# A change to a kernel

A Trainium2 kernel in raw Bass. Each change is traced through the code before it is run; then its result is given, and at the end why.

## The inputs

The reference program's inputs, by name, type and shape:

~~~text
x: float32 [128, 32, 128]
cond_1024: float32 [128, 128]
L0_cond_Wm: float32 [128, 768]
L0_cond_bm: float32 [768]
L0_cond_Lam_re: float32 [32]
L0_cond_Lam_im: float32 [32]
L0_cond_B_re: float32 [32, 128]
L0_cond_B_im: float32 [32, 128]
L0_cond_C_re: float32 [128, 32]
L0_cond_C_im: float32 [128, 32]
L0_cond_D_diag: float32 [128]
L0_cond_log_step: float32 [32]
L0_cond_Wc: float32 [128, 256]
L0_cond_bc: float32 [256]
L0_cond_W1: float32 [128, 512]
L0_cond_b1: float32 [512]
L0_cond_W2: float32 [512, 128]
L0_cond_b2: float32 [128]
~~~

## The kernel

This version passes the check below. Parts that the changes do not touch are left out, as marked.

~~~python
from contextlib import ExitStack
import numpy as np
import concourse.bass as bass
from concourse import mybir
ALU = mybir.AluOpType
ACT = mybir.ActivationFunctionType
F32 = mybir.dt.float32
F32R = mybir.dt.float32r
I32 = mybir.dt.int32
STEPS = 4
PAIRS = STEPS // 2
LAST_PARTS = [slice(j, j + 1) for j in range(STEPS)]
RING = 3
# ... lines 14 to 26 left out
def conditioned_s5_block(nc, x, cond, Wm, bm, Lam_re, Lam_im, B_re, B_im, C_re, C_im, D_diag,
                         log_step, Wc, bc, W1, b1, W2, b2, out):
    NB, L, D = x.shape
    P = Lam_re.shape[0]
    FF = W1.shape[1]
    NC = L // STEPS
    NF = FF // D
    CW = STEPS * D
    R = 2 * P
    assert NB == D == 128 and P == 32 and CW == PSUM_COLUMNS and NF * D == FF
    with ExitStack() as ctx:
        def sb(name, shape, dt=F32):
            return ctx.enter_context(nc.sbuf_tensor(name, shape, dt))
        def bank(name):
            return ctx.enter_context(nc.psum_tensor(name, [128, PSUM_COLUMNS], F32))
        def sem(name):
            return ctx.enter_context(nc.semaphore(name))
        cond_sb = sb("cond_sb", [NB, D])
        condT = sb("condT", [D, NB])
        wmod = sb("wmod", [D, 8 * D])
        rows = sb("rows", [128, 9 * D])
        ones = sb("ones", [128, 128])
        ident = sb("ident", [128, 128])
        same_part = sb("same_part", [128, R])
# ... lines 51 to 56 stand in the diff
        w1_sb = sb("w1_sb", [D, FF])
        w1_hi = sb("w1_hi", [D, FF], F32R)
        w1_lo = sb("w1_lo", [D, FF], F32R)
        w2_sb = sb("w2_sb", [D, NF, D])
        b2_rows = sb("b2_rows", [64, D])
# ... lines 62 to 65 left out
        shift1T = sb("shift1T", [D, NB])
        gate_a = sb("gate_a", [NB, D])
        gate_d = sb("gate_d", [NB, D])
        d_rows = sb("d_rows", [NB, D])
        d_col = sb("d_col", [D, 1])
        d_diag = sb("d_diag", [D, D])
        scale1 = sb("scale1", [NB, D])
        shift1 = sb("shift1", [NB, D])
# ... lines 74 to 78 left out
        shift_ff = sb("shift_ff", [NB, D])
        scale2 = sb("scale2", [NB, D])
        shift2a = sb("shift2a", [NB, D])
        shift2 = sb("shift2", [NB, D])
        gate_ff = sb("gate_ff", [NB, D])
        lam_rows = sb("lam_rows", [1, 3, 4, P])
# ... lines 85 to 91 stand in the diff
        lam_bar = sb("lam_bar", [128, 2, 2])
        re_sq, im_sq, re_im = (sb(name, [128, 1]) for name in ("re_sq", "im_sq", "re_im"))
        first_sine = sb("first_sine", [1, 1])
        first_gelu = sb("first_gelu", [1, 1])
# ... lines 96 to 111 stand in the diff
        x_shifted = sb("x_shifted", [NB, RING, CW])
        skip_part = sb("skip_part", [NB, RING, CW])
        skip = sb("skip", [NB, RING, CW])
        uT = sb("uT", [D, RING, STEPS, NB])
        z = sb("z", [2 * R, NC, PAIRS, NB])
# ... lines 117 to 123 left out
        h = sb("h", [D, 2, NF, CW])
        y2 = sb("y2", [NB, NC, CW])
        raw_stats = [sb(f"raw_stats{k}", [NB, NC, STEPS, 6]) for k in (1, 2)]
        mean_var = [sb(f"mean_var{k}", [NB, NC, STEPS, 2]) for k in (1, 2)]
        var_eps = [sb(f"var_eps{k}", [NB, NC, STEPS]) for k in (1, 2)]
        neg_mean = [sb(f"neg_mean{k}", [NB, NC, STEPS]) for k in (1, 2)]
        rstd = [sb(f"rstd{k}", [NB, NC, STEPS]) for k in (1, 2)]
        norm_bias = [sb(f"norm_bias{k}", [NB, NC, STEPS]) for k in (1, 2)]
        minus_half = sb("minus_half", [NB, STEPS])
        p_t1, p_t2 = bank("p_t1"), bank("p_t2")
# ... lines 134 to 136 left out
        p_h = [bank("p_h0"), bank("p_h1")]
        p_y = [bank("p_y0"), bank("p_y1")]
        last_banks = [p_y[(NC - 1) % 2], p_c, p_t1, p_b]
        x_landed = [sem(f"x_landed{c}") for c in range(NC)]
        log_step_landed, lam_landed, b_landed, c_landed = (sem("log_step_landed"), sem("lam_landed"), sem("b_landed"),
                                                           sem("c_landed"))
        cond_landed, wmod_a_landed, wmod_landed = sem("cond_landed"), sem("wmod_a_landed"), sem("wmod_landed")
        wc_landed, bm_landed, bc_landed, d_landed = sem("wc_landed"), sem("bm_landed"), sem("bc_landed"), sem("d_landed")
        w1_landed, w2_landed, b1_landed, b2_landed = (sem("w1_landed"), sem("w2_landed"), sem("b1_landed"),
                                                      sem("b2_landed"))
        const_chain, ident_ready = sem("const_chain"), sem("ident_ready")
        ones_ready, ones_r_ready, signs_ready = sem("ones_ready"), sem("ones_r_ready"), sem("signs_ready")
        rows_zeroed = sem("rows_zeroed")
# ... lines 150 to 156 stand in the diff
        bT_odd_zeroed, d_col_landed, d_diag_ready = sem("bT_odd_zeroed"), sem("d_col_landed"), sem("d_diag_ready")
# ... lines 158 to 165 stand in the diff
        modT_ready, skip_tables_ready = sem("modT_ready"), sem("skip_tables_ready")
        modulation2_ready, ff_tables_ready = sem("modulation2_ready"), sem("ff_tables_ready")
        w1_hi_ready, w1_split = sem("w1_hi_ready"), sem("w1_split")
        b2_hi_ready, b2_split_ready = sem("b2_hi_ready"), sem("b2_split_ready")
        raw_ready, stats_ready = [sem("raw1_ready"), sem("raw2_ready")], [sem("stats1_ready"), sem("stats2_ready")]
# ... lines 171 to 183 left out
        even, odd = slice(0, R), slice(R, 2 * R)
        direct_norm2 = [*range(EARLY), NC - 1]
        def over_steps(table):
            return table[:, :].unsqueeze(1).to_broadcast([128, STEPS, 128])
        def by_parity(ap):
            return ap.rearrange("p (k e d) -> p e k d", e=2, k=PAIRS)
        def steps(ap):
            return ap.rearrange("p (s d) -> p s d", s=STEPS)
        block = ctx.enter_context(nc.Block())
        @block.sync
        def _(sp):
            def load_x(c):
                sp.dma_start(x_sb[:, c, :], x[:, c * STEPS:(c + 1) * STEPS, :].rearrange("b s d -> b (s d)")) \
                  .then_inc(x_landed[c], 16)
            def load_lam(source, k, landed):
                sp.dma_start(lam_rows[:, k, :, :], source.rearrange("(o g p) -> o g p", o=1, g=1)
                             .broadcast_to([1, 4, P])).then_inc(landed, 16)
            load_lam(log_step, 2, log_step_landed)
            load_lam(Lam_im, 1, lam_landed)
# ... lines 203 to 217 stand in the diff
            for row in (0, 32):
                sp.dma_start(b2_rows[row:row + 1, :], b2.rearrange("(o n) -> o n", o=1)).then_inc(b2_landed, 16)
            for c in range(3, NC):
                load_x(c)
            for c in range(NC - 1):
                sp.wait_ge(y2_ready, c + 1)
                sp.dma_start(out[:, c * STEPS:(c + 1) * STEPS, :].rearrange("b s d -> b (s d)"), y2[:, c, :]) \
                  .then_inc(stored, 16)
            for k, part in enumerate(LAST_PARTS):
                sp.wait_ge(y2_ready, NC + k)
                at = slice((NC - 1) * STEPS + part.start, (NC - 1) * STEPS + part.stop)
                sp.dma_start(out[:, at, :].rearrange("b s d -> b (s d)"),
                             y2[:, NC - 1, part.start * D:part.stop * D]).then_inc(stored, 16)
            sp.wait_ge(stored, 16 * (NC - 1 + len(LAST_PARTS)))
        @block.gpsimd
        def _(pool):
            count = {"const": 0}
            def const_link(ins):
                count["const"] += 1
                ins.then_inc(const_chain, 1)
                pool.wait_ge(const_chain, count["const"])
            def mark(table, offsets):
# ... lines 240 to 269 left out
            def scale_skip(c):
                s = c % RING
                pool.wait_ge(n1_ready, STEPS * (c + 1))
# ... lines 273 to 276 left out
            def add_skip(c):
# ... lines 278 to 282 left out
                pool.tensor_tensor(skip[:, s, :], skip_part[:, s, :], x_shifted[:, s, :], ALU.add) \
                    .then_inc(skip_ready, 1)
            def carry_matrices():
                def link(ins, count):
                    ins.then_inc(carry_chain, 1)
                    pool.wait_ge(carry_chain, count)
                by_row = [128, 2, R]
                re, im = lam_bar[:, 0, 0:1], lam_bar[:, 1, 0:1]
                pool.wait_ge(lam_bar_ready, 2)
                pool.tensor_tensor(re_sq[:, :], re, re, ALU.mult)
                pool.tensor_tensor(im_sq[:, :], im, im, ALU.mult)
# ... lines 294 to 300 stand in the diff
                                        lam_bar[:, 1, :].unsqueeze(2).to_broadcast(by_row), ALU.mult), 3)
                pool.tensor_tensor(carry[:, :, :], carry_part[:, :, :], carry_part2[:, :, :], ALU.add) \
                    .then_inc(carry_ready, 1)
            def second_scale():
                pool.wait_ge(ff_tables_ready, 1)
                pool.tensor_tensor(scale2[:, :], scale_c[:, :], scale_ff[:, :], ALU.mult).then_inc(modulation2_ready, 1)
            def second_shift():
                pool.tensor_tensor(shift2a[:, :], shift_c[:, :], scale_ff[:, :], ALU.mult).then_inc(table_chain, 1)
                pool.wait_ge(table_chain, 1)
                pool.tensor_tensor(shift2[:, :], shift_ff[:, :], shift2a[:, :], ALU.add).then_inc(modulation2_ready, 1)
            def shift_w(c):
# ... lines 312 to 314 left out
                pool.tensor_tensor(steps(w[:, c % RING, :]), steps(w_part[:, c % RING, :]), over_steps(shift2), ALU.add) \
                    .then_inc(w_ready, 1)
            def skip_tables():
                pool.wait_ge(skip_parts_ready, 1)
                pool.tensor_tensor(gate_d[:, :], gate_a[:, :], d_rows[:, :], ALU.mult).then_inc(table_chain, 1)
                pool.wait_ge(table_chain, 2)
                pool.tensor_tensor(skip_shift[:, :], shift1[:, :], gate_d[:, :], ALU.mult).then_inc(skip_tables_ready, 1)
                pool.tensor_tensor(skip_scale[:, :], scale1[:, :], gate_d[:, :], ALU.mult).then_inc(skip_tables_ready, 1)
            const_link(pool.memset(ident[:, :], 0.0))
            mark(ident, [0]).then_inc(ident_ready, 1)
# ... lines 325 to 329 left out
            pool.memset(bT_odd[:, 0, :], 0.0).then_inc(bT_odd_zeroed, 1)
# ... lines 331 to 335 left out
            ins = pool.tensor_tensor(other_all[:, :], other_all[:, :], minus_sign[:, :].to_broadcast([128, R]), ALU.mult)
            ins.then_inc(other_ready, 1)
            pool.wait_ge(other_ready, 1)
            pool.affine_select(out=other_part[:, :], in_=other_all[:, :], compare_op=ALU.is_ge, fill=0.0,
                               base=-R, pattern=[[0, R]], channel_multiplier=1)
            pool.dma_start(b1_rows[:, :], b1.rearrange("(f d) -> f d", f=NF)).then_inc(b1_landed, 16)
            pool.memset(cT_pair[:, :], 0.0).then_inc(cT_zeroed, 1)
# ... lines 343 to 377 left out
        def _(dve):
            count = {"chain": 0}
            def note(ins):
                count["chain"] += 1
                return ins.then_inc(chain, 1)
            def link(ins):
                note(ins)
                dve.wait_ge(chain, count["chain"])
            cells = iter(range(128))
            def cell(width=1):
                at = [next(cells) for _ in range(width)]
                return small[:, at[0]:at[-1] + 1]
            def raw_stats_of(k, c, js=range(STEPS)):
# ... lines 391 to 398 left out
                if js[-1] == STEPS - 1:
                    ins.then_inc(raw_ready[k], 1)
            def mean_var_of(k, c):
                dve.wait_ge(raw_ready[k], c + 1)
                for j in range(STEPS):
                    ins = dve.bn_aggr(mean_var[k][:, c, j, :], raw_stats[k][:, c, j, :])
                ins.then_inc(stats_ready[k], 1)
            dve.memset(ones[:, :], 1.0).then_inc(ones_ready, 1)
            dve.memset(rows[:, :], 0.0).then_inc(rows_zeroed, 1)
# ... lines 408 to 418 stand in the diff
            dve.wait_ge(lam_in_psum, 1)
            link(dve.tensor_copy(lam[:, 2:3], p_t1[:, 2:3]))
            lam_re, lam_im, log_dt = (lam[:, k:k + 1] for k in range(3))
            clamped, shifted, whole, f1, f, power = (cell() for _ in range(6))
            f2, f4, s4, s2, s1, f_power = cell(), cell(), cell(4), cell(2), cell(), cell()
            note(dve.tensor_scalar(shifted, log_dt, LOG2E, ROUND, ALU.mult, ALU.add))
            link(dve.tensor_scalar(clamped, log_dt, EXP_FLOOR, None, ALU.max))
            link(dve.tensor_scalar(whole, shifted, ROUND, -126.0, ALU.subtract, ALU.max))
            link(dve.scalar_tensor_tensor(f1, whole, -LN2_HI, clamped, ALU.mult, ALU.add))
            note(dve.scalar_tensor_tensor(f, whole, -LN2_LO, f1, ALU.mult, ALU.add))
            link(dve.tensor_scalar(power.bitcast(I32), whole, 127.0, 2.0 ** 23, ALU.add, ALU.mult))
            note(dve.tensor_tensor(f2, f, f, ALU.mult))
            link(dve.scalar_tensor_tensor(s4, series_odd[:, :], f, series_even[:, :], ALU.mult, ALU.add))
            note(dve.scalar_tensor_tensor(s2, s4[:, 1::2], f2, s4[:, 0::2], ALU.mult, ALU.add))
            note(dve.tensor_tensor(f4, f2, f2, ALU.mult))
            note(dve.tensor_tensor(f_power, f, power, ALU.mult))
            raw_stats_of(0, 0, [0])
            dve.wait_ge(chain, count["chain"])
            note(dve.scalar_tensor_tensor(s1, s2[:, 1:2], f4, s2[:, 0:1], ALU.mult, ALU.add))
            dve.wait_ge(lam_in_psum, 2)
            note(dve.tensor_copy(lam[:, 0:2], p_t2[:, 0:2]))
            dt, theta, decay_log, sq_im, norm2, inv_norm2 = (cell() for _ in range(6))
            raw_stats_of(0, 0, [1])
            dve.wait_ge(chain, count["chain"])
            note(dve.scalar_tensor_tensor(dt, s1, f_power, power, ALU.mult, ALU.add))
            raw_stats_of(0, 0, [2])
            dve.wait_ge(chain, count["chain"])
# ... lines 446 to 449 left out
            dve.wait_ge(chain, count["chain"])
            rounds_s, rounds, a1, a2, a3 = (cell() for _ in range(5))
            shifted, whole, f1, f, power, power_m1 = (cell() for _ in range(6))
            f2, f4, s4, s2, s1, f_power = cell(), cell(), cell(4), cell(2), cell(), cell()
            decay, decay_m1, ratio_re, ratio_im = (cell() for _ in range(4))
            note(dve.tensor_scalar(rounds_s, theta, float(1 / (2 * np.pi)), ROUND, ALU.mult, ALU.add))
            link(dve.tensor_scalar(shifted, decay_log, LOG2E, ROUND, ALU.mult, ALU.add))
            note(dve.tensor_scalar(rounds, rounds_s, ROUND, None, ALU.subtract))
            link(dve.tensor_scalar(whole, shifted, ROUND, None, ALU.subtract))
            mean_var_of(0, 0)
            note(dve.scalar_tensor_tensor(a1, rounds, -TWO_PI_HI, theta, ALU.mult, ALU.add))
            link(dve.scalar_tensor_tensor(f1, whole, -LN2_HI, decay_log, ALU.mult, ALU.add))
            note(dve.scalar_tensor_tensor(a2, rounds, -TWO_PI_MID, a1, ALU.mult, ALU.add))
            link(dve.scalar_tensor_tensor(f, whole, -LN2_LO, f1, ALU.mult, ALU.add))
            note(dve.scalar_tensor_tensor(a3, rounds, -TWO_PI_LO, a2, ALU.mult, ALU.add))
            link(dve.tensor_scalar(power.bitcast(I32), whole, 127.0, 2.0 ** 23, ALU.add, ALU.mult))
            note(dve.tensor_scalar(angles[:, 0:1], a3, -PI_BELOW, PI_BELOW, ALU.max, ALU.min))
            link(dve.scalar_tensor_tensor(s4, series_odd[:, :], f, series_even[:, :], ALU.mult, ALU.add))
            dve.tensor_scalar(angles[:, 1:2], angles[:, 0:1], 0.5, None, ALU.mult).then_inc(angles_ready, 1)
            note(dve.scalar_tensor_tensor(norm2, lam_re, lam_re, sq_im, ALU.mult, ALU.add))
            link(dve.tensor_tensor(f2, f, f, ALU.mult))
            note(dve.tensor_tensor(f4, f2, f2, ALU.mult))
            note(dve.scalar_tensor_tensor(s2, s4[:, 1::2], f2, s4[:, 0::2], ALU.mult, ALU.add))
            note(dve.tensor_tensor(f_power, f, power, ALU.mult))
# ... lines 474 to 486 stand in the diff
            dve.tensor_tensor(lam_bar_im, decay, sin, ALU.mult).then_inc(lam_bar_ready, 1)
            dve.wait_ge(chain, count["chain"])
# ... lines 489 to 506 stand in the diff
                   .then_inc(w1_split, 1)
            def split_b2():
                dve.wait_ge(b2_hi_ready, 1)
                dve.tensor_tensor(b2_split[32:33, :], b2_rows[32:33, :], b2_hi[32:33, :].bitcast(F32), ALU.subtract) \
                   .then_inc(b2_split_ready, 1)
            def scale_input(c):
                dve.wait_ge(n_in_psum, c + 1)
                if c == 0:
                    dve.wait_ge(modT_ready, 1)
                if c >= RING:
                    dve.wait_ge(b_done, PAIRS * (c - RING) + 1)
                dve.tensor_tensor(uT[:, c % RING, :, :], steps(p_t1[:, :]), over_steps(scale1T), ALU.mult) \
                   .then_inc(uT_ready, 1)
            def state(c, k):
                if c == 0 and k == 0:
                    dve.wait_ge(shift_state_ready, 1)
                dve.wait_ge(b_done, PAIRS * c + k + 1)
                inputs = p_t2 if c == 0 and k == 0 else p_b
                dve.tensor_tensor(z[:, c, k, :], inputs[:, k * NB:(k + 1) * NB], shift_state[:, :], ALU.add) \
                   .then_inc(z_ready, 1)
            def gate_state(c):
                dve.wait_ge(c_done, c + 1 if c < EARLY else 2 * (c + 1) - EARLY)
                if c == 0:
                    dve.wait_ge(gate_a_ready, 1)
                outputs = p_c if c < EARLY else p_split
                dve.tensor_tensor(steps(outputs), steps(outputs), over_steps(gate_a), ALU.mult).then_inc(gated_ready, 1)
            def add_state(c):
# ... lines 534 to 537 left out
                if c < EARLY:
                    dve.tensor_tensor(y1[:, c, :], p_c[:, :], skipped, ALU.add).then_inc(y1_ready, 1)
                else:
                    dve.tensor_tensor(by_parity(y1[:, c, :]), p_split.rearrange("p (e k d) -> p e k d", e=2, k=PAIRS),
                                      by_parity(skipped), ALU.add).then_inc(y1_ready, 1)
# ... lines 543 to 549 left out
            def scale_direct_w(c):
# ... lines 551 to 556 left out
                for j in range(STEPS):
                    at = slice(j * D, (j + 1) * D)
                    ins = dve.scalar_tensor_tensor(w_part[:, s, at], y1[:, c, at], mean_var[1][:, c, j, 0:1],
                                                   scale2[:, :], ALU.subtract, ALU.mult)
                ins.then_inc(w_part_ready, 1)
            def shift_direct_w(c):
# ... lines 563 to 567 left out
                for j in range(STEPS):
                    at = slice(j * D, (j + 1) * D)
                    ins = dve.scalar_tensor_tensor(w[:, s, at], w_part[:, s, at], rstd[1][:, c, j:j + 1],
                                                   shift2[:, :], ALU.mult, ALU.add)
                ins.then_inc(w_ready, 1)
            def low_v(c):
                s = c % RING
                if c >= RING:
                    dve.wait_ge(w1_done, NF * (c - RING + 1))
# ... lines 577 to 579 left out
            def add_ff(c):
# ... lines 581 to 585 left out
                dve.tensor_tensor(y2[:, c, :], ff_bank[:, :], y1[:, c, :], ALU.add).then_inc(y2_ready, 1)
            def add_last_ff():
                c = NC - 1
                for k, part in enumerate(LAST_PARTS):
                    at, ff_bank = slice(part.start * D, part.stop * D), last_banks[k]
                    by_step = [128, part.stop - part.start, D]
                    dve.wait_ge(w2_done, NC + k)
                    dve.tensor_tensor(ff_bank[:, at].rearrange("p (s d) -> p s d", d=D),
                                      ff_bank[:, at].rearrange("p (s d) -> p s d", d=D),
                                      gate_ff[:, :].unsqueeze(1).to_broadcast(by_step), ALU.mult) \
                       .then_inc(gated_ff_ready, 1)
                    dve.wait_ge(gated_ff_ready, NC + k)
                    dve.tensor_tensor(y2[:, c, at], ff_bank[:, at], y1[:, c, at], ALU.add).then_inc(y2_ready, 1)
            def raw1(c):
                raw_stats_of(0, c)
            def mean1(c):
                mean_var_of(0, c)
            def raw2(c):
                raw_stats_of(1, c)
            def mean2(c):
# ... lines 606 to 618 stand in the diff
            mean2(0)
            scale_input(1)
            scale_direct_w(0)
            shift_direct_w(0)
            state(1, 0)
# ... lines 624 to 629 stand in the diff
            add_state(1)
            raw2(1)
            mean2(1)
            state(2, 0)
            scale_direct_w(1)
            shift_direct_w(1)
            state(2, 1)
# ... lines 637 to 645 left out
            state(3, 0)
# ... lines 647 to 674 left out
        def _(act):
# ... lines 676 to 679 left out
            def norm1(c):
                if c >= 4:
                    act.wait_ge(n_in_psum, c - 3)
                    act.wait_ge(skip_part_ready, c - 3)
                act.wait_ge(rstd_ready[0], c + 1)
                for j in range(STEPS):
                    at = slice(j * D, (j + 1) * D)
                    nc.scalar.activation(n1[:, c % 4, at], x_sb[:, c, at], ACT.Identity,
                                         bias=norm_bias[0][:, c, j:j + 1], scale=rstd[0][:, c, j:j + 1]) \
                      .then_inc(n1_ready, 1)
            def norm2(c):
# ... lines 691 to 693 left out
                for j in range(STEPS):
                    at = slice(j * D, (j + 1) * D)
                    ins = nc.scalar.activation(n2[:, c % RING, at], y1[:, c, at], ACT.Identity,
                                               bias=norm_bias[1][:, c, j:j + 1], scale=rstd[1][:, c, j:j + 1])
                ins.then_inc(n2_ready, 1)
            def high_v(c):
                act.wait_ge(w_in_psum, c + 1)
                if c >= RING:
                    act.wait_ge(w1_done, NF * (c - RING + 1))
                into = v_first[:, :] if c == 0 else v_hi[:, c % RING, :]
                nc.scalar.copy(into, p_t2[:, :]).then_inc(v_hi_ready, 1)
            def gelu(f, c):
                if f == 0 and c >= 2:
                    act.wait_ge(w2_done, c - 1)
                act.wait_ge(w1_done, NF * c + f + 1)
                nc.scalar.activation(h[:, c % 2, f, :], p_h[f % 2][:, :], ACT.Gelu_apprx_tanh,
                                     bias=b1_col[:, f:f + 1]).then_inc(h_ready, 1)
            act.wait_ge(ones_ready, 1)
            nc.scalar.activation(first_sine[:, :], ones[0:1, 0:1], ACT.Sin)
            act.wait_ge(condT_in_psum, 1)
            nc.scalar.copy(condT[:, :], p_b[:, 0:NB]).then_inc(condT_ready, 1)
# ... lines 715 to 762 stand in the diff
            norm1(3)
            gelu(2, 0)
            gelu(3, 0)
# ... lines 766 to 776 stand in the diff
                gelu(2, i)
                gelu(3, i)
                if i + 1 < NC:
                    high_v(i + 1)
        @block.tensor
        def _(pe):
            def turn(dst, src, k):
                return pe.transpose(dst, src, ident[0:k, 0:k])
            def warm(free_bank, times):
                for _ in range(times):
                    pe.matmul(free_bank[:, 0:D], ident[:, :], ident[:, :], start=True, stop=True)
            def modulation(dst, first, width, bias_landed):
                pe.matmul(dst, condT[:, :], wmod[:, first:first + width], start=True, stop=False)
                pe.wait_ge(bias_landed, 16)
                return pe.matmul(dst, ones[:, :], rows[:, first:first + width], start=False, stop=True)
            def modulation_by_feature(dst, first):
                pe.matmul(dst, wmod[:, first:first + D], condT[:, :], start=True, stop=False)
                pe.wait_ge(bm_landed, 16)
                return pe.matmul(dst, rows[:, first:first + D], ones[:, :], start=False, stop=True)
            def turn_n(c):
                if c >= 1:
                    pe.wait_ge(uT_ready, c)
                for j in range(STEPS):
                    pe.wait_ge(n1_ready, STEPS * c + j + 1)
                    last = turn(p_t1[:, j * D:(j + 1) * D], n1[:, c % 4, j * D:(j + 1) * D], NB)
                last.then_inc(n_in_psum, 1)
            def turn_w(c):
# ... lines 804 to 808 left out
                for j in range(STEPS):
                    last = turn(p_t2[:, j * D:(j + 1) * D], w[:, c % RING, j * D:(j + 1) * D], NB)
                last.then_inc(w_in_psum, 1)
            def carry_state(c, k, before, state_before):
# ... lines 813 to 829 stand in the diff
                    pe.matmul(inputs[:, at], bT[:, :], by_pair[:, k, 0, :], start=True, stop=False)
                    last = pe.matmul(inputs[:, at], odd_table, by_pair[:, k, 1, :], start=False, stop=first)
                    if first:
                        last.then_inc(b_done, 1)
                    elif k == 0:
                        carry_state(c, 0, z[:, c - 1, PAIRS - 1, :], PAIRS * c)
                if c >= 1:
# ... lines 837 to 843 stand in the diff
                pe.wait_ge(z_ready, PAIRS * (c + 1))
                if c == 0:
                    pe.wait_ge(cT_ready, 1)
                else:
                    pe.wait_ge(y1_ready, c)
                for k in range(PAIRS):
                    if c < EARLY:
                        last = pe.matmul(p_c[:, 2 * k * D:2 * (k + 1) * D], z[:, c, k, :], cT_pair[:, :],
                                         start=False, stop=(k == PAIRS - 1))
                    else:
                        for e, rows in enumerate((even, odd)):
                            at = slice((2 * e + k) * D, (2 * e + k + 1) * D)
                            table = cT_pair[rows, e * D:(e + 1) * D]
                            last = pe.matmul(p_split[:, at], z[rows, c, k, :], table, start=True, stop=True)
                            if k == PAIRS - 1:
                                last.then_inc(c_done, 1)
                if c < EARLY:
                    last.then_inc(c_done, 1)
            def early_skip_shift(c):
                if c == 0:
                    pe.wait_ge(d_diag_ready, 1)
                    pe.wait_ge(modT_ready, 1)
                else:
                    pe.wait_ge(y1_ready, c)
                for j in range(STEPS):
                    pe.matmul(p_c[:, j * D:(j + 1) * D], shift1T[:, :], d_diag[:, :], start=(j == 0), stop=False)
            def early_skip(c, js):
                for j in js:
                    pe.matmul(p_c[:, j * D:(j + 1) * D], uT[:, c, j, :], d_diag[:, :], start=False, stop=False)
            def hidden(f, c):
                if f == 0:
                    pe.wait_ge(v_hi_ready, c + 1)
                    if c == 0:
                        pe.wait_ge(w1_landed, 16)
# ... lines 878 to 880 left out
                if NF * c + f >= 2:
                    pe.wait_ge(h_ready, NF * c + f - 1)
# ... lines 883 to 894 left out
                pe.matmul(p_h[f % 2][:, :], w1_hi[:, tile], lo, start=False, stop=True).then_inc(w1_done, 1)
            def ff_bias(c):
                def matmul(ff_bank, part):
                    width = part.stop - part.start
                    pe.matmul(ff_bank[:, part.start * D:part.stop * D].rearrange("p (s d) -> p s d", d=D), ones_r[:, :],
                              b2_split[:, :].unsqueeze(1).to_broadcast([128, width, D]), start=True, stop=False)
                if c == 0:
                    pe.wait_ge(b2_split_ready, 1)
                    pe.wait_ge(cT_ready, 1)
                elif c == 1:
                    pe.wait_ge(skip_parts_ready, 1)
# ... lines 906 to 909 left out
                else:
                    pe.wait_ge(y1_ready, NC)
                    pe.wait_ge(uT_ready, NC)
                    pe.wait_ge(z_ready, PAIRS * NC)
                    for ff_bank, part in zip(last_banks, LAST_PARTS):
                        matmul(ff_bank, part)
            def feed_forward(f, c, js=range(STEPS)):
                if f == 0 and c == 0:
                    pe.wait_ge(w2_landed, 16)
                pe.wait_ge(h_ready, NF * c + f + 1)
                for j in js:
                    ff_bank = last_banks[j] if c == NC - 1 else p_y[c % 2]
                    ends = f == NF - 1 and (c == NC - 1 or j == STEPS - 1)
# ... lines 923 to 926 left out
            pe.wait_ge(ident_ready, 1)
            warm(p_c, 4)
            pe.wait_ge(cond_landed, 16)
            turn(p_b[:, 0:NB], cond_sb[:, :], NB).then_inc(condT_in_psum, 1)
            pe.wait_ge(ones_ready, 1)
            pe.wait_ge(log_step_landed, 16)
            pe.matmul(p_t1[:, 2:3], lam_rows[:, 2, :, :].rearrange("o g p -> o (g p)"), ones[0:1, 0:1],
# ... lines 934 to 936 left out
            for k in range(2):
                last = pe.matmul(p_t2[:, k:k + 1], lam_rows[:, k, :, :].rearrange("o g p -> o (g p)"),
                                 ones[0:1, 0:1], start=True, stop=True)
            last.then_inc(lam_in_psum, 1)
            warm(p_c, 2)
            pe.wait_ge(condT_ready, 1)
# ... lines 943 to 976 stand in the diff
            early_skip_shift(1)
            warm(p_y[0], 4)
            state_inputs(1)
            early_skip(1, range(STEPS))
# ... lines 981 to 986 left out
            state_inputs(2)
# ... lines 988 to 1049 left out
~~~

## The check

Each version is built for the chip and then run in the instruction-level simulator with its race detector on. The run must end, and the outputs must be finite and agree with the reference within bounds. A version can fail by a data race, a semaphore race, a deadlock, NaN or inf, wrong values, a read of memory that it has not written, or a refusal by the build. The simulator fills memory that was never written with NaN and refuses most reads of bytes that still belong to an earlier tile.

## Change 1, to the kernel above

~~~diff
--- before.py
+++ after.py
@@ -51,6 +51,8 @@
         other_part = sb("other_part", [128, R])
         other_all = sb("other_all", [128, R])
         same_turned = sb("same_turned", [R, R])
+        same_q = sb("same_q", [R, 2, R])
+        other_q = sb("other_q", [R, 2, R])
         other_turned = sb("other_turned", [R, R])
         b1_rows = sb("b1_rows", [NF, D])
         b1_col = sb("b1_col", [D, NF])
@@ -85,7 +87,7 @@
         lam = sb("lam", [128, 3])
         series_even = sb("series_even", [128, 4])
         series_odd = sb("series_odd", [128, 4])
-        sign = sb("sign", [128, 1])
+        c_q = sb("c_q", [128, 2])
         minus_sign = sb("minus_sign", [128, 1])
         c_sign = sb("c_sign", [128, 1])
         small = sb("small", [128, 128])
@@ -96,16 +98,14 @@
         angles = sb("angles", [128, 2])
         sines = sb("sines", [128, 2])
         b_parts = sb("b_parts", [R, D])
-        b_swapped = sb("b_swapped", [R, D])
-        b_bar_part = sb("b_bar_part", [R, D])
-        b_bar = sb("b_bar", [R, D])
         bT = sb("bT", [D, 2 * R])
         bT_odd = sb("bT_odd", [D, 2, R])
         shift_state = sb("shift_state", [2 * R, NB])
         carry_part = sb("carry_part", [128, 2, R])
         carry_part2 = sb("carry_part2", [128, 2, R])
         carry = sb("carry", [128, 2, R])
-        c_parts = sb("c_parts", [D, 4, P])
+        c_parts = sb("c_parts", [D, 2, P])
+        cT = sb("cT", [R, D])
         cT_pair = sb("cT_pair", [2 * R, 2 * D])
         x_sb = sb("x_sb", [NB, NC, CW])
         n1 = sb("n1", [NB, 4, CW])
@@ -150,7 +150,9 @@
         chain = sem("chain")
         lam_in_psum = sem("lam_in_psum")
         angles_ready, sines_ready = sem("angles_ready"), sem("sines_ready")
-        b_bar_ready, bT_in_psum, bT_ready = sem("b_bar_ready"), sem("bT_in_psum"), sem("bT_ready")
+        bT_plain_in_psum, bT_in_psum, bT_ready = sem("bT_plain_in_psum"), sem("bT_in_psum"), sem("bT_ready")
+        cT_plain_in_psum, cT_plain_ready = sem("cT_plain_in_psum"), sem("cT_plain_ready")
+        q_ready, q_tables_ready = sem("q_ready"), sem("q_tables_ready")
         shift_state_in_psum, shift_state_ready = sem("shift_state_in_psum"), sem("shift_state_ready")
         lam_bar_ready, carry_chain, carry_ready = sem("lam_bar_ready"), sem("carry_chain"), sem("carry_ready")
         other_ready, turned_ready = sem("other_ready"), sem("turned_ready")
@@ -158,8 +160,8 @@
         gate_a_ready, gate_ff_ready, skip_parts_ready = (sem("gate_a_ready"), sem("gate_ff_ready"),
                                                          sem("skip_parts_ready"))
         table_chain = sem("table_chain")
-        cT_zeroed, cT_in_psum, cT_ready, b1_col_ready = (sem("cT_zeroed"), sem("cT_in_psum"), sem("cT_ready"),
-                                                         sem("b1_col_ready"))
+        cT_zeroed, cT_in_psum, cT_ready, b1_in_psum = (sem("cT_zeroed"), sem("cT_in_psum"), sem("cT_ready"),
+                                                         sem("b1_in_psum"))
         condT_in_psum, condT_ready = sem("condT_in_psum"), sem("condT_ready")
         modT_in_psum, mod_a_in_psum = sem("modT_in_psum"), sem("mod_a_in_psum")
         mod_b_in_psum, mod_c_in_psum = sem("mod_b_in_psum"), sem("mod_c_in_psum")
@@ -203,15 +205,12 @@
             load_lam(Lam_re, 0, lam_landed)
             load_x(0)
             sp.dma_start(wmod[:, 2 * D:6 * D], Wm[:, 2 * D:6 * D]).then_inc(wmod_landed, 16)
-            for table, upper, lower in ((b_swapped, B_im, B_re), (b_parts, B_re, B_im)):
-                sp.dma_start(table[0:P, :], upper).then_inc(b_landed, 16)
-                sp.dma_start(table[P:R, :], lower).then_inc(b_landed, 16)
+            sp.dma_start(b_parts[0:P, :], B_re).then_inc(b_landed, 16)
+            sp.dma_start(b_parts[P:R, :], B_im).then_inc(b_landed, 16)
             load_x(1)
             sp.dma_start(wmod[:, 6 * D:8 * D], Wc).then_inc(wc_landed, 16)
-            sp.dma_start(c_parts[:, 0::2, :], C_re.rearrange("d (o p) -> d o p", o=1).broadcast_to([D, 2, P])) \
-              .then_inc(c_landed, 16)
-            sp.dma_start(c_parts[:, 1::2, :], C_im.rearrange("d (o p) -> d o p", o=1).broadcast_to([D, 2, P])) \
-              .then_inc(c_landed, 16)
+            sp.dma_start(c_parts[:, 0, :], C_re).then_inc(c_landed, 16)
+            sp.dma_start(c_parts[:, 1, :], C_im).then_inc(c_landed, 16)
             load_x(2)
             sp.dma_start(w1_sb[:, :], W1).then_inc(w1_landed, 16)
             sp.dma_start(w2_sb[:, :, :], W2.rearrange("(f k) d -> k f d", k=D)).then_inc(w2_landed, 16)
@@ -294,7 +293,6 @@
                 link(pool.tensor_tensor(re_im[:, :], re, im, ALU.mult), 1)
                 pool.tensor_tensor(lam_bar[:, 0, 1:2], re_sq[:, :], im_sq[:, :], ALU.subtract)
                 link(pool.tensor_tensor(lam_bar[:, 1, 1:2], re_im[:, :], re_im[:, :], ALU.add), 2)
-                pool.wait_ge(b_bar_ready, 1)
                 pool.tensor_tensor(carry_part[:, :, :], same_part[:, :].unsqueeze(1).to_broadcast(by_row),
                                    lam_bar[:, 0, :].unsqueeze(2).to_broadcast(by_row), ALU.mult)
                 link(pool.tensor_tensor(carry_part2[:, :, :], other_part[:, :].unsqueeze(1).to_broadcast(by_row),
@@ -408,11 +406,9 @@
             for k in range(4):
                 dve.memset(series_even[:, k:k + 1], SERIES[2 * k])
                 dve.memset(series_odd[:, k:k + 1], SERIES[2 * k + 1])
-            dve.memset(sign[:, :], 1.0)
             dve.memset(minus_sign[:, :], -1.0)
             link(dve.memset(c_sign[:, :], -2.0))
             for at in (0, 2 * P):
-                dve.memset(sign[at:at + P, :], -1.0)
                 dve.memset(minus_sign[at:at + P, :], 1.0)
                 ins = dve.memset(c_sign[at:at + P, :], 2.0)
             ins.then_inc(signs_ready, 1)
@@ -474,13 +470,13 @@
             note(dve.tensor_scalar(power_m1, power, -1.0, None, ALU.add))
             link(dve.reciprocal(inv_norm2, norm2))
             note(dve.scalar_tensor_tensor(s1, s2[:, 1:2], f4, s2[:, 0:1], ALU.mult, ALU.add))
-            note(dve.tensor_tensor(ratio_re, lam_re, inv_norm2, ALU.mult))
-            link(dve.tensor_tensor(ratio_im, lam_im, inv_norm2, ALU.mult))
+            note(dve.scalar_tensor_tensor(ratio_re, lam_re, inv_norm2, c_sign[:, :], ALU.mult, ALU.mult))
+            link(dve.scalar_tensor_tensor(ratio_im, lam_im, inv_norm2, c_sign[:, :], ALU.mult, ALU.mult))
             note(dve.scalar_tensor_tensor(decay, s1, f_power, power, ALU.mult, ALU.add))
             link(dve.scalar_tensor_tensor(decay_m1, s1, f_power, power_m1, ALU.mult, ALU.add))
             sin, sin_half = sines[:, 0:1], sines[:, 1:2]
             half_sq, cos, cos_m1, num_re, t1, t2 = (cell() for _ in range(6))
-            q_re, minus_q_im, signed_q_im = (cell() for _ in range(3))
+            c_q_re, c_minus_q_im = c_q[:, 0:1], c_q[:, 1:2]
             lam_bar_re, lam_bar_im = lam_bar[:, 0, 0:1], lam_bar[:, 1, 0:1]
             dve.wait_ge(sines_ready, 1)
             note(dve.tensor_tensor(half_sq, sin_half, sin_half, ALU.mult))
@@ -489,18 +485,20 @@
             note(dve.tensor_scalar(cos, half_sq, -2.0, 1.0, ALU.mult, ALU.add))
             note(dve.tensor_scalar(cos_m1, half_sq, -2.0, None, ALU.mult))
             dve.wait_ge(lam_bar_ready, 1)
+            dve.wait_ge(other_ready, 1)
+            dve.tensor_scalar(other_turned[:, :], other_all[0:R, :], lam_bar_im[0:R, :], None, ALU.mult) \
+               .then_inc(turned_ready, 1)
+            dve.wait_ge(chain, count["chain"])
+            dve.tensor_tensor(lam_bar_re, decay, cos, ALU.mult).then_inc(lam_bar_ready, 1)
+            note(dve.scalar_tensor_tensor(num_re, decay_m1, cos, cos_m1, ALU.mult, ALU.add))
             note(dve.tensor_tensor(t1, lam_bar_im, ratio_im, ALU.mult))
             link(dve.tensor_tensor(t2, lam_bar_im, ratio_re, ALU.mult))
-            dve.tensor_tensor(lam_bar_re, decay, cos, ALU.mult).then_inc(lam_bar_ready, 1)
-            link(dve.scalar_tensor_tensor(num_re, decay_m1, cos, cos_m1, ALU.mult, ALU.add))
-            link(dve.scalar_tensor_tensor(minus_q_im, num_re, ratio_im, t2, ALU.mult, ALU.subtract))
-            note(dve.tensor_scalar(signed_q_im, minus_q_im, sign[:, :], None, ALU.mult))
-            note(dve.scalar_tensor_tensor(q_re, num_re, ratio_re, t1, ALU.mult, ALU.add))
-            dve.wait_ge(b_landed, 4 * 16)
-            dve.wait_ge(chain, count["chain"])
-            link(dve.tensor_scalar(b_bar_part[:, :], b_swapped[:, :], signed_q_im[0:R, :], None, ALU.mult))
-            dve.scalar_tensor_tensor(b_bar[:, :], b_parts[:, :], q_re[0:R, :], b_bar_part[:, :],
-                                     ALU.mult, ALU.subtract).then_inc(b_bar_ready, 1)
+            dve.wait_ge(lam_bar_ready, 2)
+            dve.wait_ge(ident_ready, 1)
+            dve.tensor_scalar(same_turned[:, :], ident[0:R, 0:R], lam_bar_re[0:R, :], None, ALU.mult) \
+               .then_inc(turned_ready, 1)
+            dve.scalar_tensor_tensor(c_minus_q_im, num_re, ratio_im, t2, ALU.mult, ALU.subtract).then_inc(q_ready, 1)
+            dve.scalar_tensor_tensor(c_q_re, num_re, ratio_re, t1, ALU.mult, ALU.add).then_inc(q_ready, 1)
             def low_w1():
                 dve.wait_ge(w1_hi_ready, 1)
                 dve.tensor_tensor(w1_lo[:, :], w1_sb[:, :], w1_hi[:, :].bitcast(F32), ALU.subtract) \
@@ -606,13 +604,12 @@
                 mean_var_of(1, c)
             scale_input(0)
             raw1(1)
+            state(0, 0)
             mean1(1)
-            state(0, 0)
             raw_stats_of(0, 2, [0, 1])
             state(0, 1)
             raw_stats_of(0, 2, [2, 3])
             mean1(2)
-            split_b2()
             gate_state(0)
             add_state(0)
             raw2(0)
@@ -624,6 +621,7 @@
             raw_stats_of(0, 3, [0, 1, 2])
             state(1, 1)
             scale_input(2)
+            split_b2()
             raw_stats_of(0, 3, [3])
             mean1(3)
             gate_state(1)
@@ -715,48 +713,54 @@
             act.wait_ge(modT_in_psum, 1)
             nc.scalar.copy(shift1T[:, :], p_y[0][:, 0:NB])
             nc.scalar.activation(scale1T[:, :], p_y[0][:, NB:2 * NB], ACT.Identity, bias=1.0).then_inc(modT_ready, 1)
+            act.wait_ge(bT_odd_zeroed, 1)
+            act.wait_ge(bT_plain_in_psum, 1)
+            nc.scalar.copy(bT_odd[:, 1, :], p_y[1][:, even]).then_inc(bT_ready, 1)
+            nc.scalar.copy(bT[:, even], p_y[1][:, even]).then_inc(bT_ready, 1)
+            act.wait_ge(mod_b_in_psum, 1)
+            nc.scalar.copy(gate_a[:, :], p_h[0][:, 0:D])
+            nc.scalar.copy(shift_ff[:, :], p_h[0][:, D:2 * D])
+            nc.scalar.copy(d_rows[:, :], p_h[0][:, 2 * D:3 * D]).then_inc(gate_a_ready, 1)
             act.wait_ge(angles_ready, 1)
             nc.scalar.activation(sines[:, :], angles[:, :], ACT.Sin).then_inc(sines_ready, 1)
             act.wait_ge(d_col_landed, 16)
             nc.scalar.activation(d_diag[:, :], ident[:, :], ACT.Identity, scale=d_col[:, :]).then_inc(d_diag_ready, 1)
+            act.wait_ge(cT_plain_in_psum, 1)
+            nc.scalar.copy(cT[:, :], p_y[0][0:R, 0:D]).then_inc(cT_plain_ready, 1)
             norm1(0)
-            act.wait_ge(lam_bar_ready, 2)
-            act.wait_ge(other_ready, 1)
-            nc.scalar.activation(other_turned[:, :], other_all[0:R, :], ACT.Identity, scale=lam_bar[0:R, 1, 0:1]) \
-              .then_inc(turned_ready, 1)
-            nc.scalar.activation(same_turned[:, :], ident[0:R, 0:R], ACT.Identity, scale=lam_bar[0:R, 0, 0:1]) \
-              .then_inc(turned_ready, 1)
-            act.wait_ge(mod_b_in_psum, 1)
-            nc.scalar.copy(gate_a[:, :], p_h[0][:, 0:D])
-            nc.scalar.copy(shift_ff[:, :], p_h[0][:, D:2 * D])
-            nc.scalar.copy(d_rows[:, :], p_h[0][:, 2 * D:3 * D]).then_inc(gate_a_ready, 1)
             act.wait_ge(mod_c_in_psum, 1)
             nc.scalar.activation(scale_ff[:, :], p_h[1][:, 0:D], ACT.Identity, bias=1.0)
             nc.scalar.activation(scale_c[:, :], p_h[1][:, 2 * D:3 * D], ACT.Identity, bias=1.0)
             nc.scalar.copy(shift_c[:, :], p_h[1][:, 3 * D:4 * D]).then_inc(ff_tables_ready, 1)
+            act.wait_ge(b1_in_psum, 1)
+            nc.scalar.copy(b1_col[:, :], p_y[0][:, D:D + NF])
             act.wait_ge(bT_in_psum, 1)
-            nc.scalar.copy(bT_odd[:, 1, :], p_t2[:, even]).then_inc(bT_ready, 1)
-            nc.scalar.copy(bT[:, :], p_t2[:, 0:2 * R]).then_inc(bT_ready, 1)
+            nc.scalar.copy(bT[:, odd], p_y[1][:, odd]).then_inc(bT_ready, 1)
+            act.wait_ge(q_ready, 1)
+            nc.scalar.activation(other_q[:, :, :], other_all[0:R, :].unsqueeze(1).to_broadcast([R, 2, R]), ACT.Identity,
+                                 scale=c_q[0:R, 1:2]).then_inc(q_tables_ready, 1)
+            act.wait_ge(q_ready, 2)
+            nc.scalar.activation(same_q[:, :, :], ident[0:R, 0:R].unsqueeze(1).to_broadcast([R, 2, R]), ACT.Identity,
+                                 scale=c_q[0:R, 0:1]).then_inc(q_tables_ready, 1)
             act.wait_ge(shift_state_in_psum, 1)
             nc.scalar.copy(shift_state[:, :], p_h[0][:, 0:NB]).then_inc(shift_state_ready, 1)
             act.wait_ge(cT_zeroed, 1)
             act.wait_ge(cT_in_psum, 1)
-            nc.scalar.activation(cT_pair[even, 0:D], p_y[0][even, 0:D], ACT.Identity, scale=c_sign[even, :])
-            nc.scalar.activation(cT_pair[odd, D:2 * D], p_y[0][odd, 0:D], ACT.Identity, scale=c_sign[odd, :])
-            nc.scalar.copy(b1_col[:, :], p_y[0][:, D:D + NF]).then_inc(cT_ready, 1)
+            nc.scalar.copy(cT_pair[even, 0:D], p_y[0][even, 2 * D:3 * D])
+            nc.scalar.copy(cT_pair[odd, D:2 * D], p_y[0][odd, 2 * D:3 * D]).then_inc(cT_ready, 1)
+            nc.scalar.activation(first_gelu[:, :], ones[0:1, 0:1], ACT.Gelu_apprx_tanh)
+            norm1(1)
             nc.scalar.copy(gate_ff[:, :], p_h[1][:, D:2 * D]).then_inc(gate_ff_ready, 1)
+            act.wait_ge(mod_a_in_psum, 1)
+            nc.scalar.copy(shift1[:, :], p_y[1][:, 0:D])
+            nc.scalar.activation(scale1[:, :], p_y[1][:, D:2 * D], ACT.Identity, bias=1.0).then_inc(skip_parts_ready, 1)
+            act.wait_ge(w1_landed, 16)
+            nc.scalar.copy(w1_hi[:, :], w1_sb[:, :]).then_inc(w1_hi_ready, 1)
+            norm1(2)
             act.wait_ge(b2_landed, 32)
             act.wait_ge(ones_r_ready, 1)
             nc.scalar.copy(b2_split[0:1, :], b2_rows[0:1, :])
             nc.scalar.copy(b2_hi[32:33, :], b2_rows[32:33, :]).then_inc(b2_hi_ready, 1)
-            norm1(1)
-            act.wait_ge(mod_a_in_psum, 1)
-            nc.scalar.copy(shift1[:, :], p_y[1][:, 0:D])
-            nc.scalar.activation(scale1[:, :], p_y[1][:, D:2 * D], ACT.Identity, bias=1.0).then_inc(skip_parts_ready, 1)
-            norm1(2)
-            act.wait_ge(w1_landed, 16)
-            nc.scalar.copy(w1_hi[:, :], w1_sb[:, :]).then_inc(w1_hi_ready, 1)
-            nc.scalar.activation(first_gelu[:, :], ones[0:1, 0:1], ACT.Gelu_apprx_tanh)
             high_v(0)
             gelu(0, 0)
             gelu(1, 0)
@@ -766,11 +770,11 @@
             high_v(1)
             for i in range(1, NC):
                 gelu(0, i)
-                if i == 1:
+                if i <= 2:
                     gelu(1, i)
                 if i + 1 < NC - 1:
                     norm2(i + 1)
-                if i >= 2:
+                if i >= 3:
                     gelu(1, i)
                 if i + 3 < NC:
                     norm1(i + 3)
@@ -813,17 +817,15 @@
                 pe.wait_ge(z_ready, state_before)
                 return pe.matmul(p_b[:, k * NB:(k + 1) * NB], carry[:, :, :].rearrange("r k p -> r (k p)"), before,
                                  start=False, stop=True)
-            def state_inputs(c):
+            def state_inputs(c, ks=range(PAIRS)):
                 pe.wait_ge(uT_ready, c + 1)
-                if c == 0:
-                    pe.wait_ge(bT_ready, 2)
-                else:
+                if c >= 1:
                     pe.wait_ge(z_ready, PAIRS * c)
                     if c > EARLY:
                         pe.wait_ge(y1_ready, c)
                 by_pair = uT[:, c % RING, :, :].rearrange("d (k e) b -> d k e b", e=2)
                 odd_table = bT_odd[:, :, :].rearrange("d k p -> d (k p)")
-                for k in range(PAIRS):
+                for k in ks:
                     at = slice(k * NB, (k + 1) * NB)
                     first = c == 0 and k == 0
                     inputs = p_t2 if first else p_b
@@ -837,7 +839,6 @@
                     last.then_inc(b_done, 1)
             def state_carried(c):
                 if c == 0:
-                    pe.wait_ge(bT_odd_zeroed, 1)
                     pe.wait_ge(carry_ready, 1)
                 carry_state(c, 1, z[:, c, 0, :], PAIRS * c + 1).then_inc(b_done, 1)
             def state_outputs(c):
@@ -943,34 +944,41 @@
             pe.wait_ge(wmod_a_landed, 16)
             modulation_by_feature(p_y[0][:, 0:NB], 0)
             modulation_by_feature(p_y[0][:, NB:2 * NB], D).then_inc(modT_in_psum, 1)
+            pe.wait_ge(b_landed, 2 * 16)
+            turn(p_y[1][:, even], b_parts[:, :], R).then_inc(bT_plain_in_psum, 1)
             pe.wait_ge(wmod_landed, 16)
             modulation(p_h[0][:, 0:2 * D], 2 * D, 2 * D, bm_landed)
             pe.wait_ge(d_landed, 16)
             pe.matmul(p_h[0][:, 2 * D:3 * D], ones[:, :], rows[:, 8 * D:9 * D], start=True, stop=True) \
               .then_inc(mod_b_in_psum, 1)
+            pe.wait_ge(modT_ready, 1)
+            pe.wait_ge(c_landed, 32)
+            turn(p_y[0][0:R, 0:D], c_parts[:, :, :].rearrange("d g p -> d (g p)"), D).then_inc(cT_plain_in_psum, 1)
             pe.wait_ge(wc_landed, 16)
             modulation(p_h[1][:, :], 4 * D, 4 * D, bc_landed).then_inc(mod_c_in_psum, 1)
+            pe.wait_ge(cT_plain_ready, 1)
+            pe.wait_ge(b1_landed, 16)
+            turn(p_y[0][:, D:D + NF], b1_rows[:, :], NF).then_inc(b1_in_psum, 1)
+            early_skip_shift(0)
             turn_n(0)
-            pe.wait_ge(modT_ready, 1)
-            pe.wait_ge(c_landed, 32)
-            turn(p_y[0][:, 0:D], c_parts[:, :, :].rearrange("d g p -> d (g p)"), D)
-            pe.wait_ge(b1_landed, 16)
-            turn(p_y[0][:, D:D + NF], b1_rows[:, :], NF).then_inc(cT_in_psum, 1)
-            early_skip_shift(0)
+            pe.wait_ge(bT_ready, 2)
             pe.wait_ge(turned_ready, 2)
-            pe.wait_ge(b_bar_ready, 1)
-            turn(p_t2[:, 0:R], b_bar[:, :], R)
-            pe.matmul(p_t2[:, R:2 * R], b_bar[:, :], same_turned[:, :], start=True, stop=False)
-            pe.matmul(p_t2[:, R:2 * R], b_bar[:, :], other_turned[:, :], start=False, stop=True).then_inc(bT_in_psum, 1)
-            pe.wait_ge(bT_ready, 2)
+            pe.matmul(p_y[1][:, odd], b_parts[:, :], other_turned[:, :], start=True, stop=False)
+            pe.matmul(p_y[1][:, odd], b_parts[:, :], same_turned[:, :], start=False, stop=True).then_inc(bT_in_psum, 1)
             pe.wait_ge(gate_a_ready, 1)
-            pe.matmul(p_h[0][:, 0:NB], bT[:, :], shift1T[:, :], start=True, stop=False)
-            pe.matmul(p_h[0][:, 0:NB], bT_odd[:, :, :].rearrange("d k p -> d (k p)"), shift1T[:, :], start=False,
-                      stop=True).then_inc(shift_state_in_psum, 1)
-            state_inputs(0)
-            early_skip(0, [0])
+            pe.matmul(p_h[0][:, 0:NB], bT_odd[:, :, :].rearrange("d k p -> d (k p)"), shift1T[:, :], start=True,
+                      stop=False)
+            pe.wait_ge(bT_ready, 3)
+            pe.matmul(p_h[0][:, 0:NB], bT[:, :], shift1T[:, :], start=False, stop=True).then_inc(shift_state_in_psum, 1)
+            state_inputs(0, [0])
+            pe.wait_ge(q_tables_ready, 2)
+            for start, table in ((True, other_q), (False, same_q)):
+                last = pe.matmul(p_y[0][:, 2 * D:3 * D], table[:, :, :].rearrange("k g p -> k (g p)"), cT[:, :],
+                                 start=start, stop=not start)
+            last.then_inc(cT_in_psum, 1)
+            state_inputs(0, [1])
             state_carried(0)
-            early_skip(0, [1, 2, 3])
+            early_skip(0, range(STEPS))
             state_outputs(0)
             modulation(p_y[1][:, 0:2 * D], 0, 2 * D, bm_landed).then_inc(mod_a_in_psum, 1)
             turn_n(1)
~~~

### Trace

1. Hunks in order.
 - SBUF: adds `same_q`, `other_q`, `c_q`, `cT`. Drops `sign`, `b_swapped`, `b_bar_part`, `b_bar`. Halves `c_parts`.
 - Semaphores: adds `bT_plain_in_psum`, `cT_plain_in_psum`, `cT_plain_ready`, `q_ready`, `q_tables_ready`, `b1_in_psum`. Drops `b_bar_ready` and `b1_col_ready`.
 - Sync: two B loads and two C loads, without copies.
 - Pool: the `b_bar_ready` wait goes.
 - Vector: `sign` memsets go; ratios are multiplied by `c_sign`; `other_turned` and `same_turned` move here; `c_q` replaces `b_bar`; `state(0, 0)` and `split_b2` move.
 - Scalar: copies are reordered through `p_y[0]`, `p_y[1]`, `p_h`; `gelu(1, 2)` moves ahead of `norm2(3)`.
 - Tensor: B goes through `p_y[1]`, C through `p_y[0]`; `state_inputs` takes `ks`; several waits move.

2. Algebra. The old code scaled B by q; the new code leaves B plain, so each state is the old one divided by q, and q must enter C. Required rows: 2(C_re q_re − C_im q_im) for partition p, −2(C_re q_im + C_im q_re) for 32+p. `c_sign` is 2 on 0:32 and −2 on 32:64, so `c_q[:, 0]` is ±2q_re and `c_q[:, 1]` is −2q_im, then +2q_im. The factor enters linearly through `ratio_re` and `ratio_im`, hence once in each of t1, t2 and the num_re products.

3. Sign of `other_q`. `minus_sign` is +1 on rows 0:32 and −1 on 32:64, and multiplies `other_all` per row. If the hidden mark puts ones at (p, 32+p) and (32+p, p), row 32+p contributes −1·2q_im·C_im to output p, and row p contributes +1·(−2q_im)·C_re to output 32+p. Both match step 2. The hidden mark is pinned by the existing `other_turned` product, which needs −lam_bar_im at (32+p, p). The values agree.

4. Shapes. `turn(p_y[0][0:R, 0:D], c_parts...)` turns [128, 64] into [64, 128]. The q matmul has K=64, M=2·64=128, N=128, so output rows 64:128 repeat rows 0:64, and `cT_pair[odd, D:2 * D]` reads them on the same partitions. B: K=64, M=128, N=64 into columns 64:128. All operands start at partition 0, except the odd copy, which is 64 to 64.

5. Vector RAW on `c_sign`. Its last slice memsets increment only `signs_ready`, which Vector does not visibly wait for. Can `ratio_re` read stale values? `link(dve.tensor_copy(lam[:, 2:3], ...))` follows and waits for its own completion, then dozens more links. The Trainium skill's Vector page says that one intervening op already removes the stale read. A wait on a later instruction's increment covers the memsets.

6. Vector chain near `lam_bar`. `lam_bar_im` raises `lam_bar_ready` to 1; `other_turned` waits for 1 and for `other_ready`. The chain wait precedes `lam_bar_re` and `num_re`. `link(t2)` waits for num_re, t1 and t2. `same_turned` waits `lam_bar_ready` 2 and `ident_ready` 1. `c_minus_q_im` then raises `q_ready` to 1 and `c_q_re` to 2; Scalar uses column 1 after 1 and column 0 after 2. One engine makes every increment of each of these semaphores, so no mixed wait arises.

7. Pool's lost wait. `carry_part` and `carry_part2` need `same_part`, `other_part` (Pool's own) and `lam_bar`, guarded by `lam_bar_ready` 2 and `carry_chain` 2. Nothing of `b_bar` was read there. Pool writes `lam_bar[:, 0, 1:2]` and `[:, 1, 1:2]`, while Vector reads index 0 only: disjoint bytes.

8. `p_y[0]` bank. Sequence: modT written, Scalar reads, `modT_ready`; C turned, Scalar copies `cT`, `cT_plain_ready`; b1 turned after that wait; then the q product. Does the q matmul overlap Scalar's `b1_col` read, which has no increment? PE waits `q_tables_ready` 2, raised by Scalar's `same_q`, queued after `b1_col` on a strict FIFO engine. After the product, `state_outputs(0)` waits `cT_ready` before the later `warm(p_y[0], 4)`. Ordered throughout.

9. `p_y[1]` bank. B turned to columns 0:64; two Scalar copies bring `bT_ready` to 2; PE waits 2 and writes columns 64:128; Scalar copies and raises 3; PE waits 3 before using `bT`, long before the `mod_a` modulation rewrites the bank. `bT_odd[:, 0, :]`: Scalar waits `bT_odd_zeroed` before raising `bT_ready`, so PE inherits the zeroing that `state_carried` used to wait for.

10. `p_h` banks. PE overwrites `p_h[0]` after `gate_a_ready`, the last of three reads. The late `gate_ff` copy reads `p_h[1]`; `hidden(0, 0)` waits `v_hi_ready` 1, raised by `high_v(0)`, which follows `gate_ff` on Scalar. `b1_col` is read by Scalar's gelu only after `w1_done`, behind `cT_ready`.

11. Load counts. `b_landed` 2·16 and `c_landed` 32 match two transfers each: full counts, as the Trainium skill's DMA page demands.

12. Deadlock trace, first chunk. PE stops at `cT_plain_ready`; Scalar needs `angles_ready` and `sines`, which need only the earlier `lam_in_psum`. PE stops at `turn_n(0)`: Scalar runs `norm1(0)` before waiting `mod_c_in_psum`. `turned_ready` 2 comes from Vector after `sines_ready`. `bT_ready` 3 follows `bT_in_psum`. `state_inputs(0, [0])` gives `b_done` 1 and Scalar gives `shift_state_ready`, so `state(0, 0)` runs. `state_carried(0)` needs `z_ready` 1 and `carry_ready`: available.

13. `state(0, 0)` ahead of `mean1(1)`: could it wait on something needing `rstd` of chunk 1? Its inputs are `b_done` 1 and `shift_state`, both reached before Scalar's `norm1(1)`. No cycle.

14. `split_b2` now follows `scale_input(2)`. Scalar raises `b2_hi_ready` after `norm1(2)`, which feeds `turn_n(2)`. A cycle needs PE to issue `ff_bias(0)` before `turn_n(2)`; those PE calls are left out, so this remains open rather than shown.

15. The gelu loop: i=1 and i=2 issue gelu(1) before norm2, i≥3 after; each runs once. `gelu(1, 2)` waits `w1_done` 10. Whether PE wants chunk 3's w before `hidden(1, 2)` lies in left-out lines.

16. `early_skip_shift(0)` still starts `p_c` with `start=(j == 0)`; all `early_skip(0)` and output matmuls accumulate afterwards, with `uT` ready from `state_inputs`.

17. Weighing: no printed line gives a fault. The riskiest new access is the q matmul into `p_y[0]`, closed by `pe.wait_ge(q_tables_ready, 2)`. The residual risk is a deadlock through the moved `split_b2` or gelu. The forecast is a pass.

Verdict before the run: it passes the check (chance of passing: 84 in 100).

### Result

The version passed the check. It also gave the right result on a Trainium2 chip.

## Why change 1 passed

A near version failed with a data race:

~~~text
PsumBankConflict: PSUM bank conflict (core 0): PE WRITE(p_y0) and the earlier Activation READ(p_y0) both use PSUM bank 6, partitions 0-31, and nothing orders them: the earlier instruction is Activation instruction #27 and engine PE is only synchronized with Activation instructions through #25.
Prior Instruction I-847 : ACT TensorCopy out=[dt.float32@b1_col_set:[[4, 128], [1, 4]]] in=[dt.float32@p_y0_set+128:[[512, 128], [1, 4]]] 
[cut]
~~~

From that version to this one:

~~~diff
--- before.py
+++ after.py
@@ -161,6 +161,6 @@
                                                          sem("skip_parts_ready"))
         table_chain = sem("table_chain")
-        cT_zeroed, cT_in_psum, cT_ready, b1_col_ready = (sem("cT_zeroed"), sem("cT_in_psum"), sem("cT_ready"),
-                                                         sem("b1_col_ready"))
+        cT_zeroed, cT_in_psum, cT_ready, b1_in_psum = (sem("cT_zeroed"), sem("cT_in_psum"), sem("cT_ready"),
+                                                         sem("b1_in_psum"))
         condT_in_psum, condT_ready = sem("condT_in_psum"), sem("condT_ready")
         modT_in_psum, mod_a_in_psum = sem("modT_in_psum"), sem("mod_a_in_psum")
@@ -733,4 +733,6 @@
             nc.scalar.activation(scale_c[:, :], p_h[1][:, 2 * D:3 * D], ACT.Identity, bias=1.0)
             nc.scalar.copy(shift_c[:, :], p_h[1][:, 3 * D:4 * D]).then_inc(ff_tables_ready, 1)
+            act.wait_ge(b1_in_psum, 1)
+            nc.scalar.copy(b1_col[:, :], p_y[0][:, D:D + NF])
             act.wait_ge(bT_in_psum, 1)
             nc.scalar.copy(bT[:, odd], p_y[1][:, odd]).then_inc(bT_ready, 1)
@@ -743,5 +745,4 @@
             act.wait_ge(shift_state_in_psum, 1)
             nc.scalar.copy(shift_state[:, :], p_h[0][:, 0:NB]).then_inc(shift_state_ready, 1)
-            nc.scalar.copy(b1_col[:, :], p_y[0][:, D:D + NF])
             act.wait_ge(cT_zeroed, 1)
             act.wait_ge(cT_in_psum, 1)
@@ -958,5 +959,5 @@
             pe.wait_ge(cT_plain_ready, 1)
             pe.wait_ge(b1_landed, 16)
-            turn(p_y[0][:, D:D + NF], b1_rows[:, :], NF)
+            turn(p_y[0][:, D:D + NF], b1_rows[:, :], NF).then_inc(b1_in_psum, 1)
             early_skip_shift(0)
             turn_n(0)
~~~

The easiest place to break was bank `p_y[0]`. It holds the turned `b1_rows` in columns `D:D + NF` and later takes the new `cT` products in `2 * D:3 * D`. Disjoint columns do not help: the message names the bank and partitions 0-31, and the Trainium skill's PSUM page says any two engines on one bank and quadrant at once collide.

In the near version Scalar copied `b1_col` after `same_q` and the `shift_state` copy. The tensor engine's last Scalar wait before the products was `pe.wait_ge(q_tables_ready, 2)`, met by `same_q`. Counting the printed Scalar instructions back from #27 makes `same_q` #25, the instruction through which the message says the engines are synchronized.

Here the copy stands before the `bT[:, odd]` copy, `other_q` and `same_q`, so the same wait now covers it on Scalar's strict FIFO. Moved ahead of both `act.wait_ge(bT_in_psum, 1)` and `act.wait_ge(shift_state_in_psum, 1)`, whose increments the tensor engine makes after the turn, the copy needed its own proof that the turn had finished; `act.wait_ge(b1_in_psum, 1)`, raised by that turn, supplies it. The deciding rule, from the message and that page, is that the write must be ordered after the read, for example by a wait on that read or on a later Scalar copy or activation. The run on the chip was also right.

The trace in hindsight. The forecast was right. Step 8 decided it: it asked whether the q matmul overlaps the `b1_col` read and closed it with `q_tables_ready` 2, raised by `same_q` behind that read.

Step 5, "dozens more links": 13 printed `link` calls lie between the `lam[:, 2:3]` copy and `ratio_re`, and the four left-out lines cannot make dozens. Step 12, "need only the earlier `lam_in_psum`": before `angles`, `mean_var_of(0, 0)` also waits for `raw_ready[0]`.

Steps 14 and 15 stopped at left-out tensor-engine lines; the pass settles that the moved `split_b2` and `gelu(1, 2)` do not deadlock. Step 13's `rstd` question also touched left-out lines.

To carry over. When a matmul output is added to a PSUM bank that another engine still reads, find the last read of any column there and check that the write is ordered after it, for example by a wait met by that read or a later compute instruction of the same FIFO engine. When such a read moves earlier, check that a wait still proves its data was written.
